# A change to a kernel

A Trainium2 kernel in Tile. Each change is traced through the code before it is run; then its result is given, and at the end why.

## The kernel

This version passes the check below.

~~~python
from contextlib import ExitStack
import concourse.bass as bass
import concourse.tile as tile
from concourse import mybir
from concourse.bass import ts
from concourse.masks import make_identity
from concourse._compat import with_exitstack
F32 = mybir.dt.float32
AF = mybir.ActivationFunctionType
ALU = mybir.AluOpType
AX = mybir.AxisListType
P = 128
EPS = 1e-5
PAGE = 32
ROPE_THETA = 10000.0
@with_exitstack
def kernel_body(
    ctx: ExitStack,
    tc: tile.TileContext,
    x: bass.AP,
    Mq: bass.AP,
    Mk: bass.AP,
    Mv: bass.AP,
    wq: bass.AP,
    w_down: bass.AP,
    wk_up: bass.AP,
    wv_up: bass.AP,
    wo: bass.AP,
    w_gate: bass.AP,
    b_gate: bass.AP,
    W1: bass.AP,
    b1: bass.AP,
    W2: bass.AP,
    b2: bass.AP,
    c_rope: bass.AP,
    c_page: bass.AP,
    c_col: bass.AP,
    c_sel: bass.AP,
    out: bass.AP,
):
    nc = tc.nc
    B, T, D = x.shape
    E, _, FF = W1.shape
    L = w_down.shape[1]
    KS = 64
    HA = Mq.shape[1] // KS
    NT = 4
    NG = B * T // (NT * P)
    NM = FF // P
    const = ctx.enter_context(tc.tile_pool(name="const", bufs=1))
    xp = ctx.enter_context(tc.tile_pool(name="xp", bufs=6))
    ln = ctx.enter_context(tc.tile_pool(name="ln", bufs=2))
    big = ctx.enter_context(tc.tile_pool(name="big", bufs=2))
    mid = ctx.enter_context(tc.tile_pool(name="mid", bufs=2))
    sm = ctx.enter_context(tc.tile_pool(name="sm", bufs=4))
    PSUM = bass.MemoryType.PSUM
    pm = ctx.enter_context(tc.tile_pool(name="pm", bufs=2, space=PSUM))
    ps = ctx.enter_context(tc.tile_pool(name="ps", bufs=1, space=PSUM))
    pf = ctx.enter_context(tc.tile_pool(name="pf", bufs=2, space=PSUM))
    po = ctx.enter_context(tc.tile_pool(name="po", bufs=2, space=PSUM))
    def misc(name):
        return pm.tile([P, 512], F32, tag="m", name=name)
    def accum(name):
        return po.tile([P, 512], F32, tag="o", name=name)
    def expert(name):
        return pf.tile([P, 512], F32, tag="f", name=name)
    def two_banks(name):
        return ps.tile([P, 2, 512], F32, tag="s", name=name)
    def new_x(name):
        return xp.tile([P, NT, D], F32, tag="x", name=name)
    x_rows = x.rearrange("b t d -> (b t) d")
    xs = [new_x(f"x_in{g}") for g in range(NG)]
    def load_x(g):
        nc.sync.dma_start(
            xs[g], x_rows[ts(g, NT * P), :].rearrange("(n p) d -> p n d", p=P)
        )
    def const_tile(shape, name, src, eng=None):
        t = const.tile(shape, F32, tag=name, name=name)
        (eng or nc.sync).dma_start(t, src)
        return t
    load_x(0)
    Mq_sb = const_tile([D, HA * KS], "Mq_sb", Mq)
    Mk_sb = const_tile([D, HA * KS], "Mk_sb", Mk)
    Mv_sb = const_tile([D, P], "Mv_sb", Mv)
    col = const_tile([P, 14], "col", c_col)
    load_x(1)
    wg_sb = const_tile([D, E], "wg_sb", w_gate)
    bg_sb = const_tile([P, E], "bg_sb", b_gate.partition_broadcast(P))
    sel = const_tile([E, E, P], "sel", c_sel)
    b1_rows = const_tile([E * NM, P], "b1_rows", b1.rearrange("e (m p) -> (e m) p", p=P))
    b2_rows = const_tile([E, D], "b2_rows", b2)
    W1_sb = const.tile([D, E, FF], F32, tag="W1_sb", name="W1_sb")
    W2_sb = const.tile([P, E, NM, D], F32, tag="W2_sb", name="W2_sb")
    for e in range(E):
        nc.sync.dma_start(W1_sb[:, e, :], W1[e])
        nc.sync.dma_start(W2_sb[:, e, :, :], W2[e].rearrange("(m p) d -> p m d", p=P))
    for g in range(2, NG):
        load_x(g)
    wq_sb = const_tile([D, D], "wq_sb", wq)
    wd_sb = const_tile([D, L], "wd_sb", w_down)
    wk_sb = const_tile([L, D], "wk_sb", wk_up)
    wv_sb = const_tile([L, D], "wv_sb", wv_up)
    wo_sb = const_tile([D, D], "wo_sb", wo)
    rope = const_tile([P, 4, 2 * D], "rope", c_rope)
    page = const_tile([P, 2, T], "page", c_page)
    ident = const.tile([P, P], F32, tag="ident", name="ident")
    make_identity(nc, ident)
    neg_half = const.tile([P, NT], F32, tag="neg_half", name="neg_half")
    nc.gpsimd.memset(neg_half, -0.5)
    section = [col[:, r : r + 1] for r in range(4)]
    even_v, odd_v = col[:, 4:5], col[:, 5:6]
    first = col[:, 6:14]
    b1T = const.tile([P, E * NM], F32, tag="b1T", name="b1T")
    b2T = const.tile([P, E], F32, tag="b2T", name="b2T")
    pb = misc("pb")
    nc.tensor.transpose(pb[:, 0 : E * NM], b1_rows, ident[: E * NM, : E * NM])
    nc.tensor.transpose(pb[:, 64 : 64 + E], b2_rows, ident[:E, :E])
    nc.scalar.copy(b1T, pb[:, 0 : E * NM])
    nc.scalar.copy(b2T, pb[:, 64 : 64 + E])
    extra = const.tile([P, 2, 4, T], F32, tag="extra", name="extra")
    for w in range(2):
        for r in range(4):
            nc.gpsimd.tensor_scalar(
                extra[:, w, r, :], page[:, w, :], section[(r + 1) % 4], None, ALU.mult
            )
    def layernorm_T(xt, name):
        mv = sm.tile([P, NT, 2], F32, tag="mv", name=f"mv_{name}")
        for i in range(NT):
            st = sm.tile([P, 6], F32, tag="st", name=f"st_{name}_{i}")
            nc.vector.bn_stats(st, xt[:, i, :])
            nc.vector.bn_aggr(mv[:, i, :], st)
        rstd = sm.tile([P, NT], F32, tag="rstd", name=f"rstd_{name}")
        ve = sm.tile([P, NT], F32, tag="ve", name=f"ve_{name}")
        nc.vector.tensor_scalar(ve, mv[:, :, 1], EPS, None, ALU.add)
        nc.gpsimd.tensor_tensor(rstd, ve, neg_half, ALU.pow)
        h = ln.tile([P, NT, D], F32, tag="h", name=f"h_{name}")
        pt = misc(f"pt_{name}")
        for i in range(NT):
            nc.vector.tensor_scalar(
                h[:, i, :], xt[:, i, :], mv[:, i, 0:1], rstd[:, i : i + 1],
                ALU.subtract, ALU.mult,
            )
            nc.tensor.transpose(pt[:, ts(i, P)], h[:, i, :], ident)
        hT = ln.tile([P, NT * P], F32, tag="hT", name=f"hT_{name}")
        nc.scalar.copy(hT, pt)
        return hT
    def add_transposed(xt, yT, name):
        pt = misc(f"pt_{name}")
        for i in range(NT):
            nc.tensor.transpose(pt[:, ts(i, P)], yT[:, ts(i, P)], ident)
        xn = new_x(f"x_{name}")
        nc.vector.tensor_add(
            xn.rearrange("p n d -> p (n d)"), xt.rearrange("p n d -> p (n d)"), pt
        )
        return xn
    def attn_a(g, xt):
        n = f"a{g}"
        hT = layernorm_T(xt, n)
        qT = big.tile([P, HA, HA, 32], F32, tag="q8", name=f"qT_{n}")
        kT = big.tile([P, HA, HA, 32], F32, tag="k8", name=f"kT_{n}")
        for j0 in range(0, HA, 2):
            for w_sb, dst in ((Mq_sb, qT), (Mk_sb, kT)):
                pq = misc(f"pq_{n}_{j0}").rearrange("p (j t) -> p j t", j=2)
                for jj in range(2):
                    for b in range(2):
                        nc.tensor.matmul(
                            pq[ts(b, KS), jj, :],
                            lhsT=w_sb[:, ts(j0 + jj, KS)],
                            rhs=hT[:, ts(b, T)],
                            start=True,
                            stop=True,
                        )
                src = pq.rearrange("p j (h t) -> p j h t", t=32)
                dv = dst[:, :, j0 : j0 + 2, :].rearrange("p h j t -> p j h t")
                if dst is qT:
                    nc.scalar.mul(dv, src, 1.0 / KS ** 0.5)
                else:
                    nc.vector.tensor_copy(dv, src)
        pv = misc(f"pv_{n}")
        for i in range(NT):
            nc.tensor.matmul(
                pv[:, ts(i, P)], lhsT=hT[:, ts(i, P)], rhs=Mv_sb, start=True, stop=True
            )
        v = mid.tile([P, NT, 2, 4, 16], F32, tag="v", name=f"v_{n}")
        nc.scalar.copy(v.rearrange("p n c i d -> p (n c i d)"), pv)
        vs = mid.tile([P, 2, NT, 4, 16], F32, tag="vs", name=f"vs_{n}")
        for j in range(4):
            for i in range(4):
                nc.gpsimd.tensor_copy(
                    vs[ts(i, 32), :, :, j, :].rearrange("p c n d -> p n c d"),
                    v[ts(j, 32), :, :, i, :],
                )
        vs_b = vs.rearrange("p c (b n) j d -> p b c (n j d)", b=2)
        pav = [
            accum(f"pav_{n}_{b}").rearrange("p (h j t) -> p h j t", h=HA, j=2)
            for b in range(2)
        ]
        def scores(h):
            S = two_banks(f"S_{n}_{h}")
            for c in range(2):
                for b in range(2):
                    nc.tensor.matmul(
                        S[:, b, ts(c, T)],
                        lhsT=kT[ts(b, KS), h, 4 * c : 4 * c + 4, :],
                        rhs=qT[ts(b, KS), h, :, :],
                        start=True,
                        stop=True,
                    )
            nmax = sm.tile([P, 2, 2], F32, tag="nmax", name=f"nmax_{n}_{h}")
            nc.vector.tensor_reduce(
                nmax, S.rearrange("p b (c t) -> p b c t", c=2), AX.X, ALU.max, negate=True
            )
            ex = mid.tile([P, 2, 2, T], F32, tag="ex", name=f"ex_{n}_{h}", bufs=3)
            den = sm.tile([P, 2, 2], F32, tag="den", name=f"den_{n}_{h}")
            for b in range(2):
                for c in range(2):
                    nc.scalar.activation(
                        ex[:, b, c, :], S[:, b, ts(c, T)], AF.Exp,
                        bias=nmax[:, b, c : c + 1], accum_out=den[:, b, c : c + 1],
                    )
            rden = sm.tile([P, 2, 2], F32, tag="rden", name=f"rden_{n}_{h}")
            nc.vector.reciprocal(rden, den)
            vh = mid.tile([P, 2, 2, P], F32, tag="vh", name=f"vh_{n}_{h}")
            nc.gpsimd.tensor_tensor(
                vh, vs_b, rden.unsqueeze(3).to_broadcast([P, 2, 2, P]), ALU.mult
            )
            return ex, vh
        def values(h, ex, vh):
            for b in range(2):
                for c in range(2):
                    for q in range(4):
                        nc.tensor.matmul(
                            pav[b][ts(q, 32), h, :, :],
                            lhsT=vh[:, b, c, ts(q, 32)],
                            rhs=ex[:, b, c, ts(q, 64)],
                            start=(c == 0),
                            stop=(c == 1),
                        )
        pending = None
        for h in range(HA):
            now = (h, *scores(h))
            if pending:
                values(*pending)
            pending = now
            yield
        values(*pending)
        yT = mid.tile([P, 2, T], F32, tag="yT", name=f"yT_{n}")
        for b in range(2):
            yv = yT[:, b, :].rearrange("p (h t) -> p h t", t=32)
            tmp = mid.tile([P, HA, 32], F32, tag="ytmp", name=f"ytmp_{n}_{b}")
            nc.vector.tensor_scalar(tmp, pav[b][:, :, 0, :], even_v, None, ALU.mult)
            nc.vector.scalar_tensor_tensor(
                yv, pav[b][:, :, 1, :], odd_v, tmp, ALU.mult, ALU.add
            )
        return add_transposed(xt, yT.rearrange("p b t -> p (b t)"), n)
    def ffn(g, xt, n):
        n = f"{n}{g}"
        hT = layernorm_T(xt, n)
        pg = misc(f"pg_{n}")
        for i in range(NT):
            nc.tensor.matmul(
                pg[:, ts(i, E)], lhsT=hT[:, ts(i, P)], rhs=wg_sb, start=True, stop=True
            )
        def small(name):
            return sm.tile([P, NT, E], F32, tag=name, name=f"{name}_{n}", bufs=2)
        def row(name):
            return sm.tile([P, NT], F32, tag=name, name=f"{name}_{n}", bufs=2)
        def wide(t):
            return t.unsqueeze(2).to_broadcast([P, NT, E])
        def over_tiles(t):
            return t.unsqueeze(1).to_broadcast([P, NT, E])
        lg, d, eq, sc, ex, wt = (small(s) for s in ("lg", "d", "eq", "sc", "gex", "wt"))
        mx, m2, den, pr = (row(s) for s in ("mx", "m2", "gden", "pr"))
        nc.vector.tensor_tensor(
            lg, pg[:, : NT * E].rearrange("p (n e) -> p n e", e=E), over_tiles(bg_sb), ALU.add
        )
        nc.vector.tensor_reduce(mx, lg, AX.X, ALU.max)
        nc.vector.tensor_tensor(d, lg, wide(mx), ALU.subtract)
        nc.scalar.activation(ex, d, AF.Exp)
        nc.vector.tensor_tensor(eq, lg, wide(mx), ALU.is_equal)
        nc.vector.tensor_tensor(sc, eq, over_tiles(first), ALU.mult)
        nc.vector.tensor_reduce(m2, sc, AX.X, ALU.max)
        nc.vector.tensor_tensor(eq, sc, wide(m2), ALU.is_equal)
        nc.vector.tensor_reduce(den, ex, AX.X, ALU.add)
        nc.vector.reciprocal(pr, den)
        nc.vector.tensor_tensor(wt, eq, wide(pr), ALU.mult)
        pw = misc(f"pw_{n}")
        for i in range(NT):
            nc.tensor.transpose(pw[:E, ts(i, P)], wt[:, i, :], ident)
        wT = sm.tile([E, NT * P], F32, tag="wT", name=f"wT_{n}", bufs=1)
        nc.scalar.copy(wT, pw[:E, :])
        def hidden(e):
            h1 = big.tile([P, NM, NT * P], F32, tag="h1", name=f"h1_{n}_{e}")
            for m in range(NM):
                H = expert(f"H_{n}_{e}_{m}")
                bias = b1T[:, e * NM + m : e * NM + m + 1]
                nc.tensor.matmul(
                    H, lhsT=W1_sb[:, e, ts(m, P)], rhs=hT, start=True, stop=True
                )
                if m % 2 == 0:
                    nc.scalar.activation(h1[:, m, :], H, AF.Relu, bias=bias)
                else:
                    nc.vector.tensor_scalar(h1[:, m, :], H, bias, 0.0, ALU.add, ALU.max)
            return h1
        acc = mid.tile([P, NT * P], F32, tag="acc", name=f"acc_{n}")
        def project(e, h1):
            pw = misc(f"pwb_{n}_{e}")
            nc.tensor.matmul(pw, lhsT=sel[:, e, :], rhs=wT, start=True, stop=True)
            wb = mid.tile([P, NT * P], F32, tag="wb", name=f"wb_{n}_{e}")
            nc.scalar.copy(wb, pw)
            py = expert(f"py_{n}_{e}")
            for m in range(NM):
                nc.tensor.matmul(
                    py, lhsT=W2_sb[:, e, m, :], rhs=h1[:, m, :],
                    start=(m == 0), stop=(m == NM - 1),
                )
            dst = acc if e == 0 else mid.tile([P, NT * P], F32, tag="part", name=f"part_{n}_{e}")
            nc.vector.scalar_tensor_tensor(dst, py, b2T[:, e : e + 1], wb, ALU.add, ALU.mult)
            if e:
                nc.gpsimd.tensor_add(acc, acc, dst)
        pending = None
        for e in range(E):
            now = (e, hidden(e))
            if pending:
                project(*pending)
            pending = now
            yield
        project(*pending)
        return add_transposed(xt, acc, n)
    def attn_b(g, xt):
        n = f"b{g}"
        hT = layernorm_T(xt, n)
        HB, DH = 16, D // 16
        def projected(name, lhs, rhs):
            p = misc(f"p{name}_{n}")
            for i in range(NT):
                nc.tensor.matmul(
                    p[:, ts(i, P)], lhsT=lhs[:, ts(i, P)], rhs=rhs, start=True, stop=True
                )
            return p
        def rotated(p, w, name):
            t1 = mid.tile([P, 2, 2 * D], F32, tag="rt1", name=f"rt1_{name}_{n}", bufs=1)
            t2 = mid.tile([P, 2, D, 2], F32, tag="rt2", name=f"rt2_{name}_{n}", bufs=1)
            nc.vector.tensor_tensor(
                t1, p.rearrange("p (b c) -> p b c", b=2),
                rope[:, 2 * w : 2 * w + 1, :].to_broadcast([P, 2, 2 * D]), ALU.mult,
            )
            p2 = p.rearrange("p (b c y) -> p b c y", b=2, y=2)
            s2 = rope[:, 2 * w + 1, :].rearrange("p (c y) -> p c y", y=2)
            for y in range(2):
                nc.vector.tensor_tensor(
                    t2[:, :, :, y], p2[:, :, :, 1 - y],
                    s2[:, :, y].unsqueeze(1).to_broadcast([P, 2, D]), ALU.mult,
                )
            rt = mid.tile([P, NT, D], F32, tag="rt", name=f"rt_{name}_{n}", bufs=1)
            nc.gpsimd.tensor_add(
                rt.rearrange("p n d -> p (n d)"),
                t1.rearrange("p b c -> p (b c)"),
                t2.rearrange("p b c y -> p (b c y)"),
            )
            pt = misc(f"prt_{name}_{n}")
            for i in range(NT):
                nc.tensor.transpose(pt[:, ts(i, P)], rt[:, i, :], ident)
            xT = big.tile([P, 4, 2, T], F32, tag=("q8", "k8")[w], name=f"{name}T_{n}")
            for r in range(4):
                nc.vector.scalar_tensor_tensor(
                    xT[:, r, :, :], pt.rearrange("p (b t) -> p b t", b=2), section[r],
                    extra[:, w, r : r + 1, :].to_broadcast([P, 2, T]), ALU.mult, ALU.add,
                )
            return xT
        qT = rotated(projected("q", hT, wq_sb), 0, "q")
        pl = misc(f"pl_{n}")
        nc.tensor.matmul(pl[:L, :], lhsT=wd_sb, rhs=hT, start=True, stop=True)
        latT = mid.tile([L, NT * P], F32, tag="latT", name=f"latT_{n}", bufs=1)
        nc.scalar.copy(latT, pl[:L, :])
        kT = rotated(projected("k", latT, wk_sb), 1, "k")
        vz = big.tile([P, NT, 4, D], F32, tag="vz", name=f"vz_{n}", bufs=1)
        nc.gpsimd.memset(vz, 0.0)
        pv = projected("v", latT, wv_sb).rearrange(
            "p (n g r d) -> p n g r d", n=NT, r=4, d=DH
        )
        for r in range(4):
            nc.scalar.copy(
                vz[:, :, r, :].rearrange("p n (g r d) -> p n g r d", r=4, d=DH)[:, :, :, r, :],
                pv[:, :, :, r, :],
            )
        yT = mid.tile([P, 2, T], F32, tag="yT", name=f"yT_{n}")
        for b in range(2):
            den = sm.tile([P, 2, HB], F32, tag="bden", name=f"bden_{n}_{b}", bufs=2)
            pav = accum(f"pav_{n}_{b}")
            def scores(r, gp):
                S = two_banks(f"S_{n}_{b}_{r}_{gp}")
                for gg in range(2):
                    rows = ts(2 * gp + gg, 32)
                    nc.tensor.matmul(
                        S[:, gg, 0:P], lhsT=qT[rows, r, b, 0:P], rhs=kT[rows, r, b, 0:P],
                        start=True, stop=True,
                    )
                    nc.tensor.matmul(
                        S[:, gg, P : 3 * P], lhsT=qT[rows, r, b, P:T], rhs=kT[rows, r, b, :],
                        start=True, stop=True,
                    )
                nmax = sm.tile([P, 2, 2], F32, tag="bnmax", name=f"bnmax_{n}_{b}_{r}_{gp}")
                spans = (slice(0, P), slice(P, 3 * P))
                for c in range(2):
                    nc.vector.tensor_reduce(
                        nmax[:, c, :], S[:, :, spans[c]], AX.X, ALU.max, negate=True
                    )
                ex = mid.tile([P, 2, 3 * P], F32, tag="bex", name=f"bex_{n}_{b}_{r}_{gp}", bufs=3)
                for gg in range(2):
                    h = 4 * (2 * gp + gg) + r
                    for c in range(2):
                        nc.scalar.activation(
                            ex[:, gg, spans[c]], S[:, gg, spans[c]], AF.Exp,
                            bias=nmax[:, c, gg : gg + 1], accum_out=den[:, c, h : h + 1],
                        )
                return ex
            def values(r, gp, ex):
                for gg in range(2):
                    rows = ts(2 * gp + gg, 32)
                    pt = misc(f"pet_{n}_{b}_{r}_{gp}_{gg}")
                    for k in range(3):
                        nc.tensor.transpose(pt[:, ts(k, P)], ex[:, gg, ts(k, P)], ident)
                    eT = mid.tile(
                        [P, 3 * P], F32, tag="eT", name=f"eT_{n}_{b}_{r}_{gp}_{gg}", bufs=4
                    )
                    nc.any.tensor_copy(eT, pt[:, : 3 * P])
                    nc.tensor.matmul(
                        pav[rows, 0:T], lhsT=vz[:, 2 * b, r, rows], rhs=eT[:, 0:T],
                        start=(r == 0), stop=False,
                    )
                    nc.tensor.matmul(
                        pav[rows, P:T], lhsT=vz[:, 2 * b + 1, r, rows], rhs=eT[:, T : 3 * P],
                        start=False, stop=(r == 3),
                    )
            pending = None
            for r in range(4):
                for gp in range(2):
                    now = (r, gp, scores(r, gp))
                    if pending:
                        values(*pending)
                    pending = now
                    yield
            values(*pending)
            rden = sm.tile([P, 2, HB], F32, tag="brden", name=f"brden_{n}_{b}", bufs=2)
            nc.vector.reciprocal(rden, den)
            rx = mid.tile([P, 2, HB, DH], F32, tag="rx", name=f"rx_{n}_{b}", bufs=1)
            nc.gpsimd.tensor_copy(rx, rden.unsqueeze(3).to_broadcast([P, 2, HB, DH]))
            pr = misc(f"pr_{n}_{b}")
            for c in range(2):
                nc.tensor.transpose(
                    pr[:, ts(c, P)], rx[:, c, :, :].rearrange("p h d -> p (h d)"), ident
                )
            rT = mid.tile([P, T], F32, tag="rT", name=f"rT_{n}_{b}", bufs=1)
            nc.scalar.copy(rT, pr[:, :T])
            nc.vector.tensor_tensor(yT[:, b, :], pav[:, :T], rT, ALU.mult)
        py = projected("y", yT.rearrange("p b t -> p (b t)"), wo_sb)
        xn = new_x(f"x_{n}")
        nc.vector.tensor_add(
            xn.rearrange("p n d -> p (n d)"), xt.rearrange("p n d -> p (n d)"), py
        )
        return xn
    out_rows = out.rearrange("b t d -> (b t) d")
    def store(g):
        nc.sync.dma_start(
            out_rows[ts(g, NT * P), :].rearrange("(n p) d -> p n d", p=P), xs[g]
        )
    def together(*stages):
        running = [[0.0, 1.0 / n, g, make(g)] for g, n, make in stages if 0 <= g < NG]
        while running:
            stage = min(running, key=lambda r: r[0])
            stage[0] += stage[1]
            try:
                next(stage[3])
            except StopIteration as done:
                xs[stage[2]] = done.value
                running.remove(stage)
    for step in range(NG + 2):
        together(
            (step, 9, lambda g: attn_a(g, xs[g])),
            (step - 1, 9, lambda g: ffn(g, xs[g], "f")),
        )
        together(
            (step - 1, 17, lambda g: attn_b(g, xs[g])),
            (step - 2, 9, lambda g: ffn(g, xs[g], "e")),
        )
        if step >= 2:
            store(step - 2)
_INS = [
    "L0_attn_a_x", "L0_attn_a_Mq", "L0_attn_a_Mk", "L0_attn_a_Mv",
    "L0_attn_b_wq", "L0_attn_b_w_down", "L0_attn_b_wk_up", "L0_attn_b_wv_up", "L0_attn_b_wo",
    "L0_ffn_w_gate", "L0_ffn_b_gate", "L0_ffn_W1", "L0_ffn_b1", "L0_ffn_W2", "L0_ffn_b2",
]
_OUTS = [((8, 256, 128), "float32")]
def _constants():
    import numpy as np
    T, D, HB, E = 256, 128, 16, 8
    DH = D // HB
    inv = 1.0 / ROPE_THETA ** (np.arange(0, DH, 2, dtype=np.float32) / DH)
    ang = np.outer(np.arange(T, dtype=np.float32), inv)
    cos, sin = np.cos(ang), np.sin(ang)
    c = np.tile(np.repeat(cos, 2, axis=1), (1, HB))
    s = np.tile(np.stack([-sin, sin], axis=-1).reshape(T, DH), (1, HB))
    scale = 1.0 / np.sqrt(np.float32(DH))
    rope = np.stack([c * scale, s * scale, c, s])
    rope = rope.reshape(4, 2, P, D).transpose(2, 0, 1, 3).reshape(P, 4, 2 * D)
    p = np.arange(P)
    pages = np.arange(T) // PAGE
    mine = pages[None, :] == (p % 8)[:, None]
    later = pages[None, :] > (p % 8)[:, None]
    page = np.stack([np.where(mine, 1.0, 0.0), np.where(later, -(2.0 ** 100), 0.0)], axis=1)
    col = np.zeros((P, 14))
    for r in range(4):
        col[:, r] = (p % 32) // 8 == r
    col[:, 4] = (p // 16) % 2 == 0
    col[:, 5] = (p // 16) % 2 == 1
    col[:, 6:14] = E - np.arange(E)
    sel = np.repeat(np.eye(E)[:, :, None], P, axis=2)
    return {
        name: np.ascontiguousarray(a, dtype=np.float32)
        for name, a in (("c_rope", rope), ("c_page", page), ("c_col", col), ("c_sel", sel))
    }
def kernel(**inputs):
    import numpy as _np
    import concourse.bacc as _bacc
    import concourse.tile as _tile
    from concourse import mybir as _mybir
    from concourse.bass_utils import run_bass_kernel_spmd as _run
    nc = _bacc.Bacc("TRN2", target_bir_lowering=False, num_devices=1)
    arrays, args = {}, []
    given = {name: _np.ascontiguousarray(inputs[name]) for name in _INS}
    for name, a in {**given, **_constants()}.items():
        arrays[f"in_{name}_dram"] = a
        args.append(nc.dram_tensor(f"in_{name}_dram", a.shape, _mybir.dt.from_np(a.dtype), kind="ExternalInput").ap())
    for i, (shape, dtype) in enumerate(_OUTS):
        dt = _mybir.dt.from_np(_np.dtype(dtype))
        args.append(nc.dram_tensor(f"out_{i}_dram", shape, dt, kind="ExternalOutput").ap())
    with _tile.TileContext(nc) as tc:
        kernel_body(tc, *args)
    r = _run(nc, [arrays], core_ids=[0])
    got = tuple(r.results[0][f"out_{i}_dram"] for i in range(len(_OUTS)))
    return got[0]
~~~

## The check

Each version is built for the chip and then run in the instruction-level simulator with its race detector on. The run must end, and the outputs must be finite and agree with the reference within bounds. A version can fail by a data race, a semaphore race, a deadlock, NaN or inf, wrong values, a read of memory that it has not written, or a refusal by the build. The simulator fills memory that was never written with NaN and refuses most reads of bytes that still belong to an earlier tile. Tile gives a tile its slot at its first write; tiles of one tag take their slots in the order in which the code first writes them, while other ready work may be reordered; a deadlock over slots is found when the kernel is built.

## Change 1, to the kernel above

~~~diff
--- before.py
+++ after.py
@@ -6,6 +6,7 @@
 from concourse.masks import make_identity
 from concourse._compat import with_exitstack
 F32 = mybir.dt.float32
+I32 = mybir.dt.int32
 AF = mybir.ActivationFunctionType
 ALU = mybir.AluOpType
 AX = mybir.AxisListType
@@ -47,8 +48,12 @@
     NT = 4
     NG = B * T // (NT * P)
     NM = FF // P
+    TH = B * T // 2
+    NTH = TH // P
+    CAP = 192
+    NS = E * CAP // P
     const = ctx.enter_context(tc.tile_pool(name="const", bufs=1))
-    xp = ctx.enter_context(tc.tile_pool(name="xp", bufs=6))
+    xp = ctx.enter_context(tc.tile_pool(name="xp", bufs=8))
     ln = ctx.enter_context(tc.tile_pool(name="ln", bufs=2))
     big = ctx.enter_context(tc.tile_pool(name="big", bufs=2))
     mid = ctx.enter_context(tc.tile_pool(name="mid", bufs=2))
@@ -58,6 +63,7 @@
     ps = ctx.enter_context(tc.tile_pool(name="ps", bufs=1, space=PSUM))
     pf = ctx.enter_context(tc.tile_pool(name="pf", bufs=2, space=PSUM))
     po = ctx.enter_context(tc.tile_pool(name="po", bufs=2, space=PSUM))
+    hbm = ctx.enter_context(tc.tile_pool(name="hbm", bufs=1, space=bass.MemoryType.DRAM))
     def misc(name):
         return pm.tile([P, 512], F32, tag="m", name=name)
     def accum(name):
@@ -86,7 +92,6 @@
     load_x(1)
     wg_sb = const_tile([D, E], "wg_sb", w_gate)
     bg_sb = const_tile([P, E], "bg_sb", b_gate.partition_broadcast(P))
-    sel = const_tile([E, E, P], "sel", c_sel)
     b1_rows = const_tile([E * NM, P], "b1_rows", b1.rearrange("e (m p) -> (e m) p", p=P))
     b2_rows = const_tile([E, D], "b2_rows", b2)
     W1_sb = const.tile([D, E, FF], F32, tag="W1_sb", name="W1_sb")
@@ -103,13 +108,31 @@
     wo_sb = const_tile([D, D], "wo_sb", wo)
     rope = const_tile([P, 4, 2 * D], "rope", c_rope)
     page = const_tile([P, 2, T], "page", c_page)
+    b2x = const.tile([P, NS // 3, 3, D], F32, tag="b2x", name="b2x")
+    b2_pairs = b2.rearrange("(p two) d -> two p d", two=2)
+    nc.sync.dma_start(b2x[:, :, 0, :], b2_pairs[0].partition_broadcast(P))
+    nc.sync.dma_start(b2x[0:64, :, 1, :], b2_pairs[0].partition_broadcast(64))
+    nc.sync.dma_start(b2x[64:P, :, 1, :], b2_pairs[1].partition_broadcast(64))
+    nc.sync.dma_start(b2x[:, :, 2, :], b2_pairs[1].partition_broadcast(P))
     ident = const.tile([P, P], F32, tag="ident", name="ident")
     make_identity(nc, ident)
+    ones = const.tile([P, P], F32, tag="ones", name="ones")
+    nc.gpsimd.memset(ones, 1.0)
+    earlier = const.tile([P, P], F32, tag="earlier", name="earlier")
+    nc.gpsimd.affine_select(
+        earlier, ones, [[1, P]], ALU.is_gt, 0.0, base=0, channel_multiplier=-1
+    )
+    zeros = mid.tile([P, 4 * D], F32, tag="rt", name="zeros", bufs=1)
+    nc.gpsimd.memset(zeros, 0.0)
+    over = const.tile([P, 1], F32, tag="over", name="over")
+    nc.gpsimd.memset(over, 0.0)
     neg_half = const.tile([P, NT], F32, tag="neg_half", name="neg_half")
     nc.gpsimd.memset(neg_half, -0.5)
     section = [col[:, r : r + 1] for r in range(4)]
     even_v, odd_v = col[:, 4:5], col[:, 5:6]
     first = col[:, 6:14]
+    region = const.tile([P, E], F32, tag="region", name="region")
+    nc.vector.tensor_scalar(region, first, -float(TH), float(TH * E), ALU.mult, ALU.add)
     b1T = const.tile([P, E * NM], F32, tag="b1T", name="b1T")
     b2T = const.tile([P, E], F32, tag="b2T", name="b2T")
     pb = misc("pb")
@@ -123,7 +146,7 @@
             nc.gpsimd.tensor_scalar(
                 extra[:, w, r, :], page[:, w, :], section[(r + 1) % 4], None, ALU.mult
             )
-    def layernorm_T(xt, name):
+    def layernorm_T(xt, name, h=None):
         mv = sm.tile([P, NT, 2], F32, tag="mv", name=f"mv_{name}")
         for i in range(NT):
             st = sm.tile([P, 6], F32, tag="st", name=f"st_{name}_{i}")
@@ -133,7 +156,8 @@
         ve = sm.tile([P, NT], F32, tag="ve", name=f"ve_{name}")
         nc.vector.tensor_scalar(ve, mv[:, :, 1], EPS, None, ALU.add)
         nc.gpsimd.tensor_tensor(rstd, ve, neg_half, ALU.pow)
-        h = ln.tile([P, NT, D], F32, tag="h", name=f"h_{name}")
+        if h is None:
+            h = ln.tile([P, NT, D], F32, tag="h", name=f"h_{name}")
         pt = misc(f"pt_{name}")
         for i in range(NT):
             nc.vector.tensor_scalar(
@@ -247,13 +271,13 @@
         yT = mid.tile([P, 2, T], F32, tag="yT", name=f"yT_{n}")
         for b in range(2):
             yv = yT[:, b, :].rearrange("p (h t) -> p h t", t=32)
-            tmp = mid.tile([P, HA, 32], F32, tag="ytmp", name=f"ytmp_{n}_{b}")
+            tmp = mid.tile([P, HA, 32], F32, tag="rx", name=f"ytmp_{n}_{b}", bufs=1)
             nc.vector.tensor_scalar(tmp, pav[b][:, :, 0, :], even_v, None, ALU.mult)
             nc.vector.scalar_tensor_tensor(
                 yv, pav[b][:, :, 1, :], odd_v, tmp, ALU.mult, ALU.add
             )
         return add_transposed(xt, yT.rearrange("p b t -> p (b t)"), n)
-    def ffn(g, xt, n):
+    def ffn_dense(g, xt, n):
         n = f"{n}{g}"
         hT = layernorm_T(xt, n)
         pg = misc(f"pg_{n}")
@@ -290,7 +314,7 @@
         wT = sm.tile([E, NT * P], F32, tag="wT", name=f"wT_{n}", bufs=1)
         nc.scalar.copy(wT, pw[:E, :])
         def hidden(e):
-            h1 = big.tile([P, NM, NT * P], F32, tag="h1", name=f"h1_{n}_{e}")
+            h1 = big.tile([P, NM, NT * P], F32, tag="q8", name=f"h1_{n}_{e}")
             for m in range(NM):
                 H = expert(f"H_{n}_{e}_{m}")
                 bias = b1T[:, e * NM + m : e * NM + m + 1]
@@ -302,11 +326,11 @@
                 else:
                     nc.vector.tensor_scalar(h1[:, m, :], H, bias, 0.0, ALU.add, ALU.max)
             return h1
-        acc = mid.tile([P, NT * P], F32, tag="acc", name=f"acc_{n}")
+        acc = mid.tile([P, NT * P], F32, tag="v", name=f"acc_{n}")
         def project(e, h1):
             pw = misc(f"pwb_{n}_{e}")
             nc.tensor.matmul(pw, lhsT=sel[:, e, :], rhs=wT, start=True, stop=True)
-            wb = mid.tile([P, NT * P], F32, tag="wb", name=f"wb_{n}_{e}")
+            wb = mid.tile([P, NT * P], F32, tag="vs", name=f"wb_{n}_{e}")
             nc.scalar.copy(wb, pw)
             py = expert(f"py_{n}_{e}")
             for m in range(NM):
@@ -314,7 +338,7 @@
                     py, lhsT=W2_sb[:, e, m, :], rhs=h1[:, m, :],
                     start=(m == 0), stop=(m == NM - 1),
                 )
-            dst = acc if e == 0 else mid.tile([P, NT * P], F32, tag="part", name=f"part_{n}_{e}")
+            dst = acc if e == 0 else mid.tile([P, NT * P], F32, tag="vh", name=f"part_{n}_{e}")
             nc.vector.scalar_tensor_tensor(dst, py, b2T[:, e : e + 1], wb, ALU.add, ALU.mult)
             if e:
                 nc.gpsimd.tensor_add(acc, acc, dst)
@@ -327,6 +351,182 @@
             yield
         project(*pending)
         return add_transposed(xt, acc, n)
+    to_expert = [
+        [hbm.tile([E, TH, D], F32, tag=f"tx{b}", name=f"tx{b}") for b in range(2)]
+    ][0]
+    of_expert = [
+        [hbm.tile([E, TH, D], F32, tag=f"ox{b}", name=f"ox{b}") for b in range(2)]
+    ][0]
+    for b in range(2):
+        for e in range(E):
+            nc.gpsimd.dma_start(
+                to_expert[b][e, 0:CAP, :].rearrange("(p n) d -> p (n d)", p=48),
+                zeros[0:48, :],
+            )
+    def by_tile(buf):
+        pairs = buf.rearrange("(p two) c d -> two p c d", two=2)
+        def rows(two, lo, hi):
+            return pairs[two, :, lo:hi, :].rearrange("p c d -> c p d")
+        return (
+            (rows(0, 0, P), slice(0, P), 0),
+            (rows(0, P, CAP), slice(0, 64), 1),
+            (rows(1, 0, 64), slice(64, P), 1),
+            (rows(1, 64, CAP), slice(0, P), 2),
+        )
+    def ffn(half, xt, n):
+        n = f"{n}{half}"
+        hs = []
+        pg = misc(f"pg_{n}")
+        for k in range(2):
+            h = ln.tile([P, NT, D], F32, tag="hf", name=f"hf_{n}_{k}", bufs=2)
+            hT = layernorm_T(xt[k], f"{n}_{k}", h)
+            hs.append(h)
+            for i in range(NT):
+                nc.tensor.matmul(
+                    pg[:, ts(k * NT + i, E)], lhsT=hT[:, ts(i, P)], rhs=wg_sb,
+                    start=True, stop=True,
+                )
+            yield
+        def small(name):
+            return sm.tile([P, NTH, E], F32, tag=f"r{name}", name=f"{name}_{n}", bufs=2)
+        def row(name, dt=F32):
+            return sm.tile([P, NTH], dt, tag=f"r{name}", name=f"{name}_{n}", bufs=2)
+        def wide(t):
+            return t.unsqueeze(2).to_broadcast([P, NTH, E])
+        def over_tiles(t):
+            return t.unsqueeze(1).to_broadcast([P, NTH, E])
+        lg, d, eq, sc, ex, rk = (small(s) for s in ("lg", "d", "eq", "sc", "gex", "rk"))
+        mx, m2, den, pr, ps_ = (row(s) for s in ("mx", "m2", "gden", "pr", "pos"))
+        nc.vector.tensor_tensor(
+            lg, pg[:, : NTH * E].rearrange("p (n e) -> p n e", e=E), over_tiles(bg_sb), ALU.add
+        )
+        nc.vector.tensor_reduce(mx, lg, AX.X, ALU.max)
+        nc.vector.tensor_tensor(eq, lg, wide(mx), ALU.is_equal)
+        nc.vector.tensor_tensor(sc, eq, over_tiles(first), ALU.mult)
+        nc.vector.tensor_reduce(m2, sc, AX.X, ALU.max)
+        nc.vector.tensor_tensor(eq, sc, wide(m2), ALU.is_equal)
+        before = misc(f"before_{n}")
+        nc.tensor.matmul(
+            before[:, : NTH * E], lhsT=earlier, rhs=eq.rearrange("p n e -> p (n e)"),
+            start=True, stop=False,
+        )
+        for i in range(NTH - 1):
+            nc.tensor.matmul(
+                before[:, (i + 1) * E : NTH * E],
+                lhsT=ones,
+                rhs=eq[:, i : i + 1, :].to_broadcast([P, NTH - 1 - i, E]),
+                start=False,
+                stop=(i == NTH - 2),
+            )
+        nc.vector.tensor_tensor(
+            rk, before[:, : NTH * E].rearrange("p (n e) -> p n e", e=E), over_tiles(region),
+            ALU.add,
+        )
+        nc.vector.tensor_tensor(rk, rk, eq, ALU.mult)
+        nc.vector.tensor_reduce(ps_, rk, AX.X, ALU.add)
+        pos = row("posi", I32)
+        nc.vector.tensor_scalar(pos, ps_, float(E * TH - 1), None, ALU.min)
+        puts = []
+        for i in range(NTH):
+            put = nc.gpsimd.indirect_dma_start(
+                out=to_expert[half].rearrange("e c d -> (e c) d"),
+                out_offset=bass.IndirectOffsetOnAxis(ap=pos[:, i : i + 1], axis=0),
+                in_=hs[i // NT][:, i % NT, :],
+                in_offset=None,
+            )
+            for other in puts:
+                tc.declare_no_dep(put.ins, other.ins, reason="rows of their own")
+            puts.append(put)
+        yield
+        nc.vector.tensor_tensor(d, lg, wide(mx), ALU.subtract)
+        nc.scalar.activation(ex, d, AF.Exp)
+        nc.vector.tensor_reduce(den, ex, AX.X, ALU.add)
+        nc.vector.reciprocal(pr, den)
+        nc.vector.tensor_tensor(rk, before[:, : NTH * E].rearrange("p (n e) -> p n e", e=E), eq, ALU.mult)
+        nc.vector.tensor_reduce(mx, rk, AX.X, ALU.max)
+        most = sm.tile([P, 1], F32, tag="most", name=f"most_{n}")
+        nc.vector.tensor_reduce(most, mx, AX.X, ALU.max)
+        nc.vector.tensor_tensor(over, over, most, ALU.max)
+        rows = ln.tile([P, NS // 3, 3, D], F32, tag="rows", name=f"rows_{n}", bufs=1)
+        for src, parts, place in by_tile(to_expert[half]):
+            nc.sync.dma_start(rows[parts, :, place, :], src)
+        yield
+        rT = ln.tile([P, NS * P], F32, tag="rT", name=f"rT_{n}", bufs=1)
+        flat = rows.rearrange("p a b d -> p (a b) d")
+        for q in range(NS // 4):
+            pt = misc(f"prt_{n}_{q}")
+            for i in range(4):
+                nc.tensor.transpose(pt[:, ts(i, P)], flat[:, 4 * q + i, :], ident)
+            nc.any.tensor_copy(rT[:, ts(q, 512)], pt)
+            yield
+        def hidden(e):
+            h1 = big.tile([P, NM, CAP], F32, tag="h1r", name=f"h1_{n}_{e}", bufs=4)
+            for m2_ in range(NM // 2):
+                H = expert(f"H_{n}_{e}_{m2_}")
+                for j in range(2):
+                    m = 2 * m2_ + j
+                    nc.tensor.matmul(
+                        H[:, ts(j, CAP)], lhsT=W1_sb[:, e, ts(m, P)],
+                        rhs=rT[:, ts(e, CAP)], start=True, stop=True,
+                    )
+                for j in range(2):
+                    m = 2 * m2_ + j
+                    bias = b1T[:, e * NM + m : e * NM + m + 1]
+                    if m2_ == 0:
+                        nc.scalar.activation(h1[:, m, :], H[:, ts(j, CAP)], AF.Relu, bias=bias)
+                    else:
+                        nc.vector.tensor_scalar(
+                            h1[:, m, :], H[:, ts(j, CAP)], bias, 0.0, ALU.add, ALU.max
+                        )
+            return h1
+        ys = ln.tile([P, NS // 3, 3, D], F32, tag="rows", name=f"ys_{n}", bufs=1)
+        def project(p, h1s):
+            py = expert(f"py_{n}_{p}")
+            for two, cols, place in ((0, slice(0, P), 0), (1, slice(64, CAP), 2)):
+                for m in range(NM):
+                    nc.tensor.matmul(
+                        py[:, ts(place, D)], lhsT=h1s[two][:, m, cols],
+                        rhs=W2_sb[:, 2 * p + two, m, :],
+                        start=(m == 0), stop=(m == NM - 1),
+                    )
+            for m in range(NM):
+                for two, cols in ((0, slice(P, CAP)), (1, slice(0, 64))):
+                    nc.tensor.matmul(
+                        py[ts(two, 64), ts(1, D)], lhsT=h1s[two][:, m, cols],
+                        rhs=W2_sb[:, 2 * p + two, m, :],
+                        start=(m == 0), stop=(m == NM - 1),
+                    )
+            nc.vector.tensor_tensor(
+                ys[:, p, :, :], py[:, : 3 * D].rearrange("p (b d) -> p b d", b=3),
+                b2x[:, p, :, :], ALU.add,
+            )
+        pending = None
+        for p in range(E // 2):
+            h1s = []
+            for two in range(2):
+                h1s.append(hidden(2 * p + two))
+                yield
+            if pending:
+                project(*pending)
+            pending = (p, h1s)
+        project(*pending)
+        for dst, parts, place in by_tile(of_expert[half]):
+            nc.sync.dma_start(dst, ys[parts, :, place, :])
+        yield
+        yg = ln.tile([P, NTH, D], F32, tag="yg", name=f"yg_{n}", bufs=1)
+        out_x = [new_x(f"x_{n}_{k}") for k in range(2)]
+        for i in range(NTH):
+            nc.gpsimd.indirect_dma_start(
+                out=yg[:, i, :],
+                out_offset=None,
+                in_=of_expert[half].rearrange("e c d -> (e c) d"),
+                in_offset=bass.IndirectOffsetOnAxis(ap=pos[:, i : i + 1], axis=0),
+            )
+            nc.vector.scalar_tensor_tensor(
+                out_x[i // NT][:, i % NT, :], yg[:, i, :], pr[:, i : i + 1],
+                xt[i // NT][:, i % NT, :], ALU.mult, ALU.add,
+            )
+        return out_x
     def attn_b(g, xt):
         n = f"b{g}"
         hT = layernorm_T(xt, n)
@@ -406,7 +606,7 @@
                     nc.vector.tensor_reduce(
                         nmax[:, c, :], S[:, :, spans[c]], AX.X, ALU.max, negate=True
                     )
-                ex = mid.tile([P, 2, 3 * P], F32, tag="bex", name=f"bex_{n}_{b}_{r}_{gp}", bufs=3)
+                ex = mid.tile([P, 2, 3 * P], F32, tag="bex", name=f"bex_{n}_{b}_{r}_{gp}", bufs=2)
                 for gg in range(2):
                     h = 4 * (2 * gp + gg) + r
                     for c in range(2):
@@ -422,7 +622,7 @@
                     for k in range(3):
                         nc.tensor.transpose(pt[:, ts(k, P)], ex[:, gg, ts(k, P)], ident)
                     eT = mid.tile(
-                        [P, 3 * P], F32, tag="eT", name=f"eT_{n}_{b}_{r}_{gp}_{gg}", bufs=4
+                        [P, 3 * P], F32, tag="eT", name=f"eT_{n}_{b}_{r}_{gp}_{gg}", bufs=3
                     )
                     nc.any.tensor_copy(eT, pt[:, : 3 * P])
                     nc.tensor.matmul(
@@ -466,26 +666,58 @@
             out_rows[ts(g, NT * P), :].rearrange("(n p) d -> p n d", p=P), xs[g]
         )
     def together(*stages):
-        running = [[0.0, 1.0 / n, g, make(g)] for g, n, make in stages if 0 <= g < NG]
+        running = [[0.0, 1.0 / n, gs, gen] for gs, n, gen in stages]
         while running:
             stage = min(running, key=lambda r: r[0])
             stage[0] += stage[1]
             try:
                 next(stage[3])
             except StopIteration as done:
-                xs[stage[2]] = done.value
+                got = done.value if isinstance(done.value, list) else [done.value]
+                for g, t in zip(stage[2], got):
+                    xs[g] = t
                 running.remove(stage)
-    for step in range(NG + 2):
-        together(
-            (step, 9, lambda g: attn_a(g, xs[g])),
-            (step - 1, 9, lambda g: ffn(g, xs[g], "f")),
-        )
-        together(
-            (step - 1, 17, lambda g: attn_b(g, xs[g])),
-            (step - 2, 9, lambda g: ffn(g, xs[g], "e")),
-        )
-        if step >= 2:
-            store(step - 2)
+    def chain(*gens):
+        got = []
+        for gen in gens:
+            got.append((yield from gen))
+        return got
+    def halves(k):
+        return [2 * k, 2 * k + 1]
+    def a_of(k):
+        return (halves(k), 18, chain(*(attn_a(g, xs[g]) for g in halves(k))))
+    def b_of(k):
+        return (halves(k), 34, chain(*(attn_b(g, xs[g]) for g in halves(k))))
+    def f_of(k, n):
+        return (halves(k), 17, ffn(k, [xs[g] for g in halves(k)], n))
+    together(a_of(0))
+    together(a_of(1), f_of(0, "f"))
+    together(b_of(0), f_of(1, "f"))
+    together(b_of(1), f_of(0, "e"))
+    for g in halves(0):
+        store(g)
+    together(f_of(1, "e"))
+    for g in halves(1):
+        store(g)
+    pov = misc("pov")
+    nc.tensor.transpose(pov[0:1, 0:P], over, ident)
+    most = sm.tile([1, 1], F32, tag="most1", name="most1")
+    nc.vector.tensor_reduce(most, pov[0:1, 0:P], AX.X, ALU.max)
+    flag = sm.tile([1, 1], I32, tag="flag", name="flag")
+    nc.vector.tensor_scalar(flag, most, CAP - 0.5, None, ALU.is_gt)
+    many = nc.values_load(flag[0:1, 0:1], min_val=0, max_val=1)
+    with tc.If(many != 0):
+        xs[:] = [new_x(f"x_again{g}") for g in range(NG)]
+        sel = ln.tile([E, E, P], F32, tag="yg", name="sel", bufs=1)
+        nc.sync.dma_start(sel, c_sel)
+        for g in range(NG):
+            load_x(g)
+        for g in range(NG):
+            together(([g], 1, attn_a(g, xs[g])))
+            together(([g], 1, ffn_dense(g, xs[g], "F")))
+            together(([g], 1, attn_b(g, xs[g])))
+            together(([g], 1, ffn_dense(g, xs[g], "E")))
+            store(g)
 _INS = [
     "L0_attn_a_x", "L0_attn_a_Mq", "L0_attn_a_Mk", "L0_attn_a_Mv",
     "L0_attn_b_wq", "L0_attn_b_w_down", "L0_attn_b_wk_up", "L0_attn_b_wv_up", "L0_attn_b_wo",
~~~

### Trace

1. Hunks in order.
- `I32`, `TH`, `NTH`, `CAP`, `NS` are added, and `xp` goes from 6 to 8 buffers.
- A DRAM pool `hbm` is added. `sel` leaves `const`.
- `b2x`, `ones`, `earlier`, `over` and `region` join `const`. `zeros` borrows tag `rt`.
- `layernorm_T` accepts an outside `h`.
- `ytmp` moves to tag `rx`. The dense FFN becomes `ffn_dense`, with h1 on `q8`, acc on `v`, wb on `vs` and part on `vh`.
- A routed `ffn` is added with `pg`, `before`, scatter, `rows`, `rT`, `h1r`, `ys`, `yg` and gather.
- `bex` goes from 3 to 2 buffers, and `eT` from 4 to 3.
- The driver becomes halves, with an overflow flag and a `tc.If` fallback.

2. Sizes. The output is 8×256×128, so T=256, D=128 and B·T=2048. NG=4, TH=1024, NTH=8, CAP=192 and NS=8·192/128=12. HA·32=T gives HA=8. FF is not printed. The added `if m2_ == 0 ... else` over `NM // 2` only makes sense for NM≥4. The old `h1` and weights at NM=8 would add 48 KiB to the passing version. NM=4 is the consistent value, so FF=512.

3. Ranks. `affine_select(earlier, ones, [[1, P]], ALU.is_gt, 0.0, ... channel_multiplier=-1)` keeps 1 where j−p>0. `before[m]` then counts rows k<m. The trip i=0 adds tile 0 to columns 8..63, and i=6 adds tile 6 to columns 56..63. The first matmul covers columns 0..63 with start, so every later one lands on set bits and adds. `region` = −1024(8−e)+8192 = 1024e. `pos` is therefore e·1024+rank, an exact integer.

4. Scatter input. Could a row of `rows` be unwritten? The zero DMAs write `[e, 0:CAP]` as 48×512, which is 192 rows of 128, for both halves and all experts. That covers everything `by_tile` reads. On the second use the stale rows are finite and never gathered.

5. Scatter order. `tc.declare_no_dep(put.ins, other.ins...)` drops edges among eight puts to one DRAM tile. Their rows differ, because ranks differ. The later `rows` load on sync must wait for all eight, and the Trainium skill says DMAs through one engine are not ordered at completion. Whether the tracker keeps all eight as writers once their mutual edges are dropped is not printed. This remains a possible race, not a shown one.

6. `by_tile` layout. Pair p holds two experts in 384 rows: place 0 is expert 2p rows 0..127, place 1 is 128..191 then 0..63 of 2p+1, and place 2 is 64..191. `rT[:, ts(e, CAP)]` at e=1 is columns 192..383, which matches. `b2x` puts bias 2p on place 0 and partitions 0..63 of place 1, and bias 2p+1 on the rest. This is consistent with `project`.

7. PSUM. `H` uses columns 0..383 of 512. In `py`, places 0 and 2 finish first. The interleaved place-1 groups write partitions 0..63 and 64..127, which are different quadrants. The skill's PSUM page keeps start flags per bank and quadrant, so neither group clears the other. The eight banks are unchanged: 2+2+2+2.

8. Slots of tag `m`. `pg` stays live across two yields and `before` across one, but `pg` is read into `lg` before `before` is first written. Only one is held at a time. Attention uses `m` tiles one after another through the other slot, so no cycle appears. `h1r` has four slots for two pairs. `ys` takes the `rows` slot after the twelve transposes that read it.

9. x slots. During `together(a_of(1), f_of(0, "f"))` there are four live tiles, two from ffn and at most two from attention, so eight suffice. The fallback's `new_x` comes after every store.

10. SBUF sum for the old version, in bytes per partition, taking L=64. The `const` pool has Mq and Mk 4096, Mv 512, col, wg and bg 128, bias rows 1024, W1 and W2 32768, wq/wk/wv/wo 2048, wd 256, sel 4096, rope 4096, page 2048, ident 512, neg_half 32, b1T and b2T 160, and extra 8192. That is 59968. The others are xp 12288, ln 8192, big 16384+16384+16384+8192=57344, mid 68608 and sm about 5376. The total is 211776, against about 208 KiB. It fits by about 1.2 KiB, in line with it passing.

11. Additions.
- const: b2x 6144, ones and earlier 1024, over and region 64, less sel 4096, give +3136.
- xp: +4096.
- ln: hf 4096, rows 6144, rT 6144 and yg 4096 give +20480.
- big: h1r is 4·192·4=3072 times 4 = 12288, less old h1 16384, giving −4096.
- mid: ytmp −2048, acc, wb and part −12288, bex −3072, eT −1536, giving −18944.
- sm: six `small` tags of 256 twice give 3072, six `row` tags of 32 twice give 384, and most, most1 and flag give 384, for +3840.

The net is 3136+4096+20480−4096−18944+3840 = +8512.

12. New total: 211776+8512 = 220288 bytes, or 215.1 KiB. Could a lifetime remove some of it? Every pool is entered on `ctx` and stays open to the end, and each tag reserves bufs times its largest tile. Rechecking mid: v, vs, vh and yT 16384, ex 12288, rt1, rt2, rt and latT 8192, bex 6144, eT 4608, rx and rT 2048, giving 49664. This equals 68608−18944. A smaller L changes wd by at most 256 bytes. The skill's SBUF page gives 224 KiB less 16 KiB of descriptor scratch, about 208 KiB. The overshoot is about 7.1 KiB.

13. Overflow. If some expert gets over 192 tokens of 1024, the gather reads `of_expert` rows never written before the flag can act. The mean is 128, and the routing data is not printed. This would come only after a build.

14. Weighing. The routing arithmetic, PSUM flags and slot orders hold. The scatter's dropped edges and the capacity are possible faults at run time. The space total exceeds the stated usable SBUF on every schedule and would be met first, when the pools are laid out. The doubt lies in the exact limit of the allocator, since the trimmed `bex` and `eT` show deliberate fitting. The forecast is a refusal for lack of space.

Verdict before the run: the build refuses it (chance of passing: 36 in 100).

### Result

The version was refused by the build.

~~~text
ValueError: Not enough space for pool "sm" with 9 kb per partition, max_allocated=0 in MemoryType.SB. There was 1.71875 kb per partition left
  Pool allocated at kernel.py:60
  line 771, in kernel: kernel_body(tc, *args)
~~~

## Trying a fix

Step 12 found the overflow. The message's 9 kb is step 11's grown `sm`, 5376 + 3840 = 9216 bytes; 1.71875 kb (1760 bytes) remained. At least 7456 bytes must go, which tiles of disjoint lifetimes can supply by sharing tags.

~~~diff
--- before.py
+++ after.py
@@ -287,12 +287,12 @@
             )
         def small(name):
-            return sm.tile([P, NT, E], F32, tag=name, name=f"{name}_{n}", bufs=2)
+            return sm.tile([P, NT, E], F32, tag=f"r{name}", name=f"{name}_{n}", bufs=2)
         def row(name):
-            return sm.tile([P, NT], F32, tag=name, name=f"{name}_{n}", bufs=2)
+            return sm.tile([P, NT], F32, tag=f"r{name}", name=f"{name}_{n}", bufs=2)
         def wide(t):
             return t.unsqueeze(2).to_broadcast([P, NT, E])
         def over_tiles(t):
             return t.unsqueeze(1).to_broadcast([P, NT, E])
-        lg, d, eq, sc, ex, wt = (small(s) for s in ("lg", "d", "eq", "sc", "gex", "wt"))
+        lg, d, eq, sc, ex, wt = (small(s) for s in ("lg", "d", "eq", "sc", "gex", "rk"))
         mx, m2, den, pr = (row(s) for s in ("mx", "m2", "gden", "pr"))
         nc.vector.tensor_tensor(
@@ -312,5 +312,5 @@
         for i in range(NT):
             nc.tensor.transpose(pw[:E, ts(i, P)], wt[:, i, :], ident)
-        wT = sm.tile([E, NT * P], F32, tag="wT", name=f"wT_{n}", bufs=1)
+        wT = mid.tile([E, NT * P], F32, tag="latT", name=f"wT_{n}", bufs=1)
         nc.scalar.copy(wT, pw[:E, :])
         def hidden(e):
@@ -514,5 +514,5 @@
             nc.sync.dma_start(dst, ys[parts, :, place, :])
         yield
-        yg = ln.tile([P, NTH, D], F32, tag="yg", name=f"yg_{n}", bufs=1)
+        yg = ln.tile([P, NTH, D], F32, tag="rows", name=f"yg_{n}", bufs=1)
         out_x = [new_x(f"x_{n}_{k}") for k in range(2)]
         for i in range(NTH):
@@ -709,5 +709,5 @@
     with tc.If(many != 0):
         xs[:] = [new_x(f"x_again{g}") for g in range(NG)]
-        sel = ln.tile([E, E, P], F32, tag="yg", name="sel", bufs=1)
+        sel = ln.tile([E, E, P], F32, tag="rows", name="sel", bufs=1)
         nc.sync.dma_start(sel, c_sel)
         for g in range(NG):
~~~

Moving `yg` and `sel` to `rows` frees 4096 bytes, `wT` on `latT` 2048, and the dense router's tags 1792: 7936 in all, leaving 480. Each `yg` follows the stores of `ys`, which its gather needs anyway; `sel` follows the last `yg`. The dense tiles live only in the fallback, where stages run one after another, so no slot cycle appears. Hidden until now are the scatter's dropped edges, the overflow gather and the conditional block, which keep the chance moderate. Chance of passing: 57 in 100.

The patched version passed the check.

The run confirms that the patched version builds and passes, so the spare 480 bytes suffice; it was not run on a chip. The patch cures the fault, since the reservation really shrinks. It gives up an overlap: with `yg` on `rows`, the next `ffn` cannot load `rows` until the last `yg` row is read. No printed line shows whether the `tc.If` branch ran. The gather past `CAP` (step 13) remains to be mended.

## Why change 1 failed

The deciding rule is that a pool must fit in what the pools laid out before it have left; it comes from the message, and the SBUF page of the Trainium skill gives about 208 KiB usable. Every pool is entered on `ctx` and stays open, so a tag costs `bufs` times its largest padded tile even where its tiles never live together. Before the change the same sum was 211776 bytes, which left about 1.2 KiB.

On a chip. The build refuses this version, so no program exists and nothing reaches a chip.

The trace in hindsight. The forecast was right. Steps 10 to 12 decided it, and by the true cause.

Step 12 is slightly off: "The overshoot is about 7.1 KiB"; the message gives 9−1.71875=7.28 KiB, 160 bytes more than the trace's total less 208 KiB. The printed lines do not explain that gap.

FF=512 in step 2 and L=64 in step 10 were inferred from unprinted shapes. The close match supports FF=512. It does not fix L, which moves the sum by only 4 bytes for each unit.

Step 9 undercounts with "four live tiles". At the end of `together(a_of(1), f_of(0, "f"))` the ffn holds two inputs while attention holds one finished output, one input and the output being written, five in all. Its conclusion that eight slots suffice still holds.

The patched version keeps the dropped scatter edges of step 5, and its run reported no race. That does not show what a chip would do. The read in step 13 is also kept; a pass on the data of the check does not cover an expert with more than 192 tokens in a half.

To carry over. When a change adds tags to pools that all stay open together, add up bufs times the largest padded tile for every tag, small-tile pools included, and compare with about 208 KiB per partition; buffers trimmed elsewhere in the same change do not show that it fits.
